# A change to a kernel

A Trainium2 kernel in raw Bass. Each change is traced through the code before it is run; then its result is given, and at the end why.

## The inputs

The reference program's inputs, by name, type and shape:

~~~text
x: float32 [6250, 160]
src: int32 [100000]
dst: int32 [100000]
edge_attr_10: float32 [100000, 10]
edge_attr_12: float32 [100000, 12]
edge_attr_3: float32 [100000, 3]
edge_attr_4: float32 [100000, 4]
edge_attr_64: float32 [100000, 64]
edge_attr_8: float32 [100000, 8]
node_vec1: float32 [6250, 1]
node_vec1_n2: float32 [6250, 1]
node_vec1_n3: float32 [6250, 1]
L0_gnn_W_sc0: float32 [64, 64]
L0_gnn_W_sc1: float32 [32, 32]
L0_gnn_W_l1_0: float32 [64, 64]
L0_gnn_W_l1_1: float32 [32, 32]
L0_gnn_W_fc1: float32 [12, 100]
L0_gnn_W_fc2: float32 [100, 192]
L0_gnn_W_l2_0: float32 [96, 64]
L0_gnn_W_l2_1: float32 [96, 32]
L1_gnn_Ws_sc_a: float32 [64, 64]
L1_gnn_Wv_sc_a: float32 [32, 32]
L1_gnn_Ws_sc_c: float32 [64, 64]
L1_gnn_Wv_sc_c: float32 [32, 32]
L1_gnn_Ws_l1_a: float32 [64, 64]
L1_gnn_Wv_l1_a: float32 [32, 32]
L1_gnn_Ws_l1_c: float32 [64, 64]
L1_gnn_Wv_l1_c: float32 [32, 32]
L1_gnn_W_fc1: float32 [10, 100]
L1_gnn_W_fc2: float32 [100, 192]
L1_gnn_Ws_l2_a: float32 [96, 96]
L1_gnn_Wv_l2_a: float32 [96, 96]
L1_gnn_Ws_l2_c: float32 [96, 96]
L1_gnn_Wv_l2_c: float32 [96, 96]
L1_gnn_Ws_l3: float32 [96, 64]
L1_gnn_Wv_l3: float32 [96, 32]
L2_gnn_W_skip0: float32 [64, 96]
L2_gnn_W_skip1: float32 [32, 32]
L2_gnn_W_nl0: float32 [64, 64]
L2_gnn_W_nl1: float32 [32, 32]
L2_gnn_W_fc1: float32 [64, 64]
L2_gnn_W_fc2: float32 [64, 224]
L2_gnn_W_out_s: float32 [96, 96]
L2_gnn_W_out_v: float32 [128, 32]
L3_gnn_sc_w0: float32 [64, 64]
L3_gnn_sc_w1: float32 [32, 32]
L3_gnn_lin1_w0: float32 [64, 64]
L3_gnn_lin1_w1: float32 [32, 32]
L3_gnn_fc_w1: float32 [8, 64]
L3_gnn_fc_w2: float32 [64, 192]
L3_gnn_lin2_w0: float32 [96, 64]
L3_gnn_lin2_w1: float32 [96, 32]
L3_gnn_lin3_w: float32 [96, 1]
~~~

## The kernel

This version passes the check below. Parts that the changes do not touch are left out, as marked.

~~~python
from contextlib import ExitStack
import numpy as np
import concourse.bass as bass
from concourse import mybir
F32 = mybir.dt.float32
I32 = mybir.dt.int32
BF16 = mybir.dt.bfloat16
U16 = mybir.dt.uint16
ALU = mybir.AluOpType
ACT = mybir.ActivationFunctionType
N = 6250
E = 100000
D = 160
BN = 123
NB = 51
NPAD = BN * NB
LAST = N - (NB - 1) * BN
EC = 782
EPAD = 128 * EC
NOKEY = NPAD - 1
G = 4
GE = 128 * G
NG = 252
ROWS = EPAD + GE
RA, RB = 36, 72
CHA, CHB = 34, 16
NCHA = EC // CHA
SB0, SB1 = 102, 144
SBU = (2, 0, 2, 0)
NT0 = 49
SLOOP = NT0 * sum(SBU)
assert SB0 + 2 * SLOOP + 2 * SB1 == EC and EC % CHA == 0
BLK, LAG = 4, 10
ND2, KT2 = 13, 3
NBK = -(-NB // BLK)
def chunks(c0, n):
    return [(c, min(CHB, c0 + n - c)) for c in range(c0, c0 + n, CHB)]
BCH = [chunks(0, SB0), chunks(SB0 + SLOOP, SB1), chunks(SB0 + 2 * SLOOP + SB1, SB1)]
BL0 = [SB0, SB0 + SLOOP + SB1]
MAGIC = 12582912.0
C_S, C_X = float(np.sin(np.pi / 8)), float(np.cos(np.pi / 8))
R3 = float(np.sqrt(3.0))
LAYERS = [
    dict(t="A", kf=12, c0=0, hid=100, wn=192, vb=96, ch=128, nch=3, scale=float(1 / np.sqrt(12.0)), fn=ACT.Silu),
    dict(t="A", kf=10, c0=12, hid=100, wn=192, vb=96, ch=128, nch=3, scale=1.0, fn=ACT.Silu),
    dict(t="B", kf=64, c0=0, hid=64, wn=224, vb=128, ch=120, nch=4, scale=1.0, fn=ACT.Relu),
    dict(t="A", kf=8, c0=22, hid=64, wn=192, vb=96, ch=128, nch=3, scale=float(1 / np.sqrt(8.0)), fn=ACT.Silu),
]
YC, SRCC, LOCC = 30, 34, 35
SHC, DSTC, LOCB, POSC = 64, 69, 70, 71
_INS = [
# ... lines 52 to 60 left out
def program(nc, A, out):
    ctx = ExitStack()
    with ctx:
        def sb(name, shape, dt=F32):
            return ctx.enter_context(nc.sbuf_tensor(name, shape, dt))
        def sem(name):
            return ctx.enter_context(nc.semaphore(name))
        TA = nc.dram_tensor("TA", (ROWS, RA), F32).ap()
        TB = nc.dram_tensor("TB", (ROWS, RB), F32).ap()
        PB = nc.dram_tensor("PB", (EPAD, RB - 64), F32).ap()
        HT = nc.dram_tensor("HT", (NPAD, D), F32).ap()
        SC = nc.dram_tensor("SC", (NPAD, 192), F32).ap()
        X = sb("X", [BN, NB, D])
        ACC = sb("ACC", [128, NB * 4 * BN])
        WK = sb("WK", [128, 11736])
        NP = WK[:, 8704:11736]
        PS = ctx.enter_context(nc.psum_tensor("PS", [128, 4096], F32))
        ident = sb("ident", [128, 128])
# ... lines 79 to 81 left out
        SA, SCC = sb("SA", [BN, NB]), sb("SCC", [BN, NB])
        STT = sb("STT", [BN, NB, 6])
        MV = sb("MV", [BN, NB, 2])
        VE, RS, NM = sb("VE", [BN, NB]), sb("RS", [BN, NB]), sb("NM", [BN, NB])
        ANG, KK, SN, CS = sb("ANG", [BN, NB]), sb("KK", [BN, NB]), sb("SN", [BN, NB]), sb("CS", [BN, NB])
        TI = [sb("TIA", [64, 256], I32), sb("TIB", [64, 256], I32)]
        BKO = [sb("BKOA", [128, 256]), sb("BKOB", [128, 256])]
        NIF = sb("NIF", [1, 1])
        NI = [sb("NIA", [1, 1], I32), sb("NIB", [1, 1], I32)]
        FLG = sb("FLG", [1, 1], I32)
        WS = [sb("WS0", [64, 128]), sb("WS1", [128, 128]), sb("WS2", [64, 160]), sb("WS3", [64, 128])]
        KV = [sb("KV0", [96, 192]), sb("KV1", [96, 2, 192]), sb("KV2", [96, 192]), sb("KV3", [96, 192])]
        F1 = [sb(f"F1_{l}", [p["kf"], p["hid"]]) for l, p in enumerate(LAYERS)]
        F2 = [sb(f"F2_{l}", [p["hid"], p["wn"]]) for l, p in enumerate(LAYERS)]
        OS = [ACC[0:96, 24000 + o:24000 + o + n] for o, n in ((0, 64), (64, 128), (192, 96), (288, 64))]
        OV = [ACC[0:p, 24352 + o:24352 + o + n] for o, n, p in ((0, 32, 96), (32, 64, 96), (96, 32, 128), (128, 32, 96))]
        OS[1], OV[1] = (t.rearrange("p (a n) -> p a n", a=2) for t in (OS[1], OV[1]))
        WO = [sb(f"WO{l}", [p["ch"], p["nch"], (160, 320, 192, 160)[l]]) for l, p in enumerate(LAYERS)]
        L3W = sb("L3W", [96, 1])
        ZERO = sb("ZERO", [128, 1])
        RSC = sb("RSC", [128, 2])
        def wk(a, n, p=128):
            return WK[0:p, a:a + n]
        keyA, keyB = wk(0, EC).bitcast(I32), wk(EC, EC).bitcast(I32)
        nxt = wk(2 * EC, EC).bitcast(I32)
# ... lines 107 to 110 left out
        PX = ACC[:, 0:EC * (RB - 64)].rearrange("p (c f) -> p c f", f=RB - 64)
# ... lines 112 to 117 left out
        LT, ONE = NP[:, 0:128], NP[:, 128:256]
        CNT, INC, OFF = (NP[:, 256 + i * NB:256 + (i + 1) * NB] for i in range(3))
        CF = NP[:, 410:411]
        GI, CMP, BASF = NP[:, 640:896], NP[0:NB, 896:1152], NP[:, 1152:1408]
        GRP, DD, DDB, NGF = NP[0:NB, 411:412], NP[0:NB, 412:413], NP[0:NB, 1408:1536], NP[0:1, 413:414]
        ICC = NP[0:NB, 414:415]
        at = 0
        def take(n, p=128):
            nonlocal at
            v = WK[0:p, at:at + n]
            at += n
            return v
        TT = [take(G * RB) for _ in range(4)]
        GB = [take(G * D).rearrange("p (t f) -> p t f", t=G) for _ in range(2)]
        ET = [take(GE) for _ in range(2)]
        HH = [take(GE) for _ in range(2)]
        OH = [take(G * BN).rearrange("p (t f) -> p t f", t=G) for _ in range(2)]
        MS = [take(G * 480) for _ in range(2)]
        tq = [take(G * 32).rearrange("p (t f) -> p t f", t=G) for _ in range(2)]
        tu = [take(G * 32).rearrange("p (t f) -> p t f", t=G) for _ in range(2)]
        ty = [take(G * 64).rearrange("p (t f) -> p t f", t=G) for _ in range(1)] * 2
        tt_ = [take(G * 64).rearrange("p (t f) -> p t f", t=G) for _ in range(1)] * 2
        tp = [take(G * 96).rearrange("p (t c f) -> p t c f", t=G, c=3) for _ in range(1)] * 2
        tw = take(G * 160).rearrange("p (t c f) -> p t c f", t=G, c=5)
        tx = take(G * 96).rearrange("p (t c f) -> p t c f", t=G, c=3)
        assert at <= 11736, at
        SL = [tw.rearrange("p t c f -> p (t c f)")[:, i * 2 * RB:(i + 1) * 2 * RB] for i in range(4)]
        stageM = [WK[:, 5464 + i * CHB * RB:5464 + (i + 1) * CHB * RB] for i in range(2)]
        h = [NP[0:BN, i * 160:(i + 1) * 160] for i in range(4)]
        hT = [NP[:, 640 + i * 384:1024 + i * 384].rearrange("p (a n) -> p a n", a=3) for i in range(2)]
        EV = [NP[0:BN, 1408 + i * 352:1760 + i * 352] for i in range(2)]
        SK = [NP[0:BN, 2112 + i * 192:2304 + i * 192] for i in range(2)]
        OUTB = WK[0:BN, 0:NB * D].rearrange("p (j d) -> p j d", j=NB)
        SB = 10
        SK3 = [WK[0:BN, NB * D + i * SB * D:NB * D + (i + 1) * SB * D].rearrange("p (j d) -> p j d", j=SB) for i in range(2)]
        OO = [WK[0:BN, 2432 + i * 192:2624 + i * 192] for i in range(2)]
        SG = [WK[0:BN, 2816 + i * 96:2912 + i * 96] for i in range(2)]
        FP = [WK[0:BN, 3008 + i * 160:3168 + i * 160] for i in range(2)]
        hz = [WK[0:BN, 3328 + i * 320:3648 + i * 320] for i in range(2)]
        RW = [NP[0:96, 1856 + i * 96:1952 + i * 96] for i in range(4)]
        RWT = [NP[0:96, 2368 + i * 96:2464 + i * 96] for i in range(4)]
        RW3s, RW3v = NP[0:96, 2880:2944], NP[0:96, 2944:2976]
        def bank(i, n=512, p=128):
            return PS[0:p, i * 512:i * 512 + n]
        psW = [PS[:, i * 1024:(i + 1) * 1024].rearrange("p (t f) -> p t f", t=G) for i in range(2)]
        psH, psT = bank(4), bank(5)
        psA = [bank(6), bank(7)]
        psN = [bank(0), bank(1)]
        psO = [bank(i) for i in (2, 3, 0, 1)]
        psC = [bank(4), bank(5)]
        nT, nR = [bank(4), bank(5)], [bank(6), bank(7)]
        s_key, s_x, s_ld, s_w, s_ws, s_sh = (sem(n) for n in ("s_key", "s_x", "s_ld", "s_w", "s_ws", "s_sh"))
        s_g, s_gm = sem("s_g"), sem("s_gm")
        s_d, s_a, s_p = sem("s_d"), sem("s_a"), sem("s_p")
        s_zf = sem("s_zf")
        s_cn, s_cp, s_pos, s_bk = sem("s_cn"), sem("s_cp"), sem("s_pos"), sem("s_bk")
        s_sq, s_sqd, s_shd = sem("s_sq"), sem("s_sqd"), sem("s_shd")
        s_fl, s_gc, s_gi, s_gd, s_gq, s_rk = (sem(n) for n in ("s_fl", "s_gc", "s_gi", "s_gd", "s_gq", "s_rk"))
        s_nx, s_tb, s_free, s_tab = sem("s_nx"), sem("s_tb"), sem("s_free"), sem("s_tab")
# ... lines 177 to 182 left out
        s_hd = [[sem(f"s_hd{l}{i}") for i in range(2)] for l in range(4)]
        s_oo, s_xo, s_wz, s_wo, s_pa, s_ox, s_tl = (sem(n) for n in ("s_oo", "s_xo", "s_wz", "s_wo", "s_pa", "s_ox", "s_tl"))
        s_sk = [[sem(f"s_sk{l}{i}") for i in range(2)] for l in (2, 3)]
        s_o, s_sg, s_hz = sem("s_o"), sem("s_sg"), sem("s_hz")
        s_an, s_sn = sem("s_an"), sem("s_sn")
        s_az, s_le, s_out = sem("s_az"), sem("s_le"), sem("s_out")
        s_go, s_pe, s_sp = sem("s_go"), sem("s_pe"), sem("s_sp")
        s_rt, s_rc, s_rp = sem("s_rt"), sem("s_rc"), sem("s_rp")
        class Edge:
            def __init__(self, l):
                self.L = [sem(f"e{l}_L{i}") for i in range(4)]
                self.G = [sem(f"e{l}_G{i}") for i in range(2)]
                self.T, self.E, self.F1, self.S, self.F2, self.M, self.A, self.V, self.D, self.N = (
                    sem(f"e{l}_{n}") for n in ("T", "E", "F1", "S", "F2", "M", "A", "V", "D", "N"))
        EG = [Edge(l) for l in range(4)]
        block = ctx.enter_context(nc.Block())
        NKEYS = 2
        loads = []
        def kron(l, a, col, W):
            t = KV[l][:, a, :] if l == 1 else KV[l][:, :]
            for c in range(3):
                loads.append((t[32 * c:32 * c + 32, col + 32 * c:col + 32 * c + 32], W))
        w = A
        loads += [(WS[0][:, 0:64], w["L0_gnn_W_l1_0"]), (WS[0][:, 64:128], w["L0_gnn_W_sc0"])]
# ... lines 207 to 227 left out
        places = []
        for l, p in enumerate(LAYERS):
            ns = 96 if l == 2 else 64
            for a in range(2 if l == 1 else 1):
                o_s = OS[l][:, a, :] if l == 1 else OS[l]
                o_v = OV[l][:, a, :] if l == 1 else OV[l]
                blocks = [(0, 96, a * 160, ns, o_s)]
                blocks += [(96 + c * p["vb"], p["vb"], a * 160 + ns + 32 * c, 32, o_v) for c in range(3)]
                for f0, m, col, nn, src in blocks:
                    for k in range(p["nch"]):
                        x0, x1 = max(f0, k * p["ch"]), min(f0 + m, (k + 1) * p["ch"])
                        if x0 < x1:
                            places.append((WO[l][x0 - k * p["ch"]:x1 - k * p["ch"], k, col:col + nn],
                                           src[x0 - f0:x1 - f0, :]))
        def ended(lo, t):
            j = t - 1 if lo == 2 else t
            return j // BLK if 0 <= j < NB and (j % BLK == BLK - 1 or j == NB - 1) else None
        def htile(l, j):
            return slice(j * BN, (j + 1) * BN)
        @block.sync
        def _(eng):
            eng.dma_start(keyA, A["keya"].rearrange("(p c) -> p c", p=128)).then_inc(s_key, 16)
            eng.dma_start(nxt, A["keyn"].rearrange("(p c) -> p c", p=128)).then_inc(s_nx, 16)
            eng.dma_start(keyB, A["keyb"].rearrange("(p c) -> p c", p=128)).then_inc(s_key, 16)
# ... lines 252 to 265 left out
            for c in range(0, EC, CHA):
                if k >= 2:
                    eng.wait_ge(s_free, k - 1)
                eng.dma_start(stage[k % 2][:, 0:CHA * RA], v[:, c * RA:(c + CHA) * RA]).then_inc(s_stg[k % 2], 16)
                k += 1
            eng.wait_ge(s_tb, 1)
            eng.dma_start(PB.rearrange("(p c) f -> p (c f)", p=128), ACC[:, 0:EC * (RB - 64)]).then_inc(s_px, 16)
            eng.wait_ge(s_px, 16)
            ev = A["eb"].rearrange("(p c) f -> p c f", p=128)
            pv = PB.rearrange("(p c) f -> p c f", p=128)
            def rows_b(t, c, m, sm):
                st = t[:, 0:m * RB].rearrange("p (c f) -> p c f", f=RB)
                eng.dma_start(st[:, :, 0:64], ev[:, c:c + m, :] if isinstance(c, int) else ev[:, bass.ds(c, m), :])\
                   .then_inc(sm, 16)
                eng.dma_start(st[:, :, 64:RB], pv[:, c:c + m, :] if isinstance(c, int) else pv[:, bass.ds(c, m), :])\
                   .then_inc(sm, 16)
# ... lines 282 to 289 left out
            def put(j):
                eng.wait_ge(s_xo, NB * 3 + j + 1)
                r = BN if j < NB - 1 else LAST
                eng.dma_start(out[j * BN:j * BN + r, :], X[0:r, j, :]).then_inc(s_out, 16)
            for l, p in enumerate(LAYERS):
                e, b = EG[l], 0 if p["t"] == "A" else 1
                R, T = (RA, TA) if b == 0 else (RB, TB)
# ... lines 297 to 300 left out
                if l:
                    eng.wait_ge(s_le, l)
                eng.wait_ge(s_bk, NKEYS)
                n = eng.value_load(NI[b][0:1, 0:1], min_val=NT0 + 1, max_val=NG // 4 - 1)
                def load(i, u):
                    eng.wait_ge(e.M, i * 4 + (u + 1))
                    if l == 2:
                        eng.wait_ge(e.N, i * 4 + (u + 1))
                    r = eng.value_load(TI[b][32:33, bass.ds(i * 4 + (u + 1), 1)], min_val=0, max_val=EPAD)
                    eng.dma_start(TT[u][:, 0:G * R], T[bass.ds(r, GE), :].rearrange("(p t) f -> p (t f)", t=G))\
                       .then_inc(e.L[u], 16)
                if l < 2:
                    def slot(i, u):
                        if not isinstance(i, int) or l:
                            eng.wait_ge(s_bs[u], i * (16 * SBU[u]) + 16 * SBU[u] * NT0 * l)
                            eng.sem_inc(s_sp, 1)
                        rows_b(SL[u], i * sum(SBU) + (BL0[l] + sum(SBU[:u])), SBU[u], s_bl[u])
                    for u in range(4):
                        load(0, u)
                    eng.wait_ge(s_xn, NB * (l + 1))
                    for i in range(2):
                        eng.wait_ge(s_hd[l][i], 16 * (NB - NB // 2 if i == 0 else NB // 2))
                    for u in (0, 2):
                        slot(0, u)
# ... lines 325 to 360 left out
        def _(eng):
# ... lines 362 to 369 left out
            eng.wait_ge(s_g, 8)
            eng.memset(ident[:, :], 0.0).then_inc(s_g, 1)
            eng.memset(LT, 1.0).then_inc(s_g, 1)
            eng.wait_ge(s_g, 10)
# ... lines 374 to 382 left out
            eng.iota(iota1[:, :], [[1, BN]], base=1, channel_multiplier=0,
                     allow_small_or_imprecise_dtypes=True).then_inc(s_g, 1)
            eng.iota(GI[:, :], [[1, 256]], base=-1, channel_multiplier=0,
                     allow_small_or_imprecise_dtypes=True).then_inc(s_gm, 1)
            k = 0
            def fill(st, sl):
                eng.tensor_copy(st[:, :, SRCC:SRCC + 1].bitcast(I32), keyB[:, sl].unsqueeze(2)).then_inc(s_prep, 1)
                eng.tensor_scalar(st[:, :, LOCC:LOCC + 1], keyA[:, sl].unsqueeze(2), 1.0, None, ALU.add).then_inc(s_prep, 1)
            def place(T, ps, st, sm):
                for q in range(st.shape[1]):
                    eng.indirect_dma_start(out=T[:, :], out_offset=bass.IndirectOffsetOnAxis(ap=ps(q), axis=0),
                                           in_=st[:, q, :], in_offset=None).then_inc(sm, 16)
# ... lines 395 to 438 left out
            for l, p in enumerate(LAYERS):
# ... lines 440 to 453 left out
                m = 32 if l >= 2 else 16
                eng.wait_ge(s_hd[l][0], m * (NB - NB // 2))
                eng.wait_ge(s_hd[l][1], m * (NB // 2))
                def gather(i, u):
                    idx = TT[u][:, 0:G * R].rearrange("p (t f) -> p t f", t=G)
                    eng.wait_ge(e.L[u], i * 16 + 16)
                    eng.wait_ge(e.M, i * 4 + (u + 3))
                    eng.sem_inc(s_go, 1)
                    for t in range(G):
                        eng.indirect_dma_start(
                            out=GB[u % 2][:, t, :], out_offset=None, in_=HT[:, :],
                            in_offset=bass.IndirectOffsetOnAxis(ap=idx[:, t, vc:vc + 1].bitcast(I32), axis=0))\
                           .then_inc(e.G[u % 2], 16)
                def scatter(i, u):
                    r = SBU[u]
                    st = SL[u][:, 0:r * RB].rearrange("p (c f) -> p c f", f=RB)
                    eng.wait_ge(s_bl[u], i * 32 + (32 * NT0 * l + 32))
                    eng.sem_inc(s_go, 1)
                    place(TB, lambda q: st[:, q, POSC:POSC + 1].bitcast(I32), st, s_bs[u])
# ... lines 473 to 482 left out
        def _(eng):
# ... lines 484 to 486 left out
            for b in range(NKEYS):
# ... lines 488 to 490 left out
                if b == 0:
                    eng.matmul(psO[1][:, 72:73], ONE, CF, start=True, stop=True)
                eng.matmul(psO[1][0:NB, 64:65], CNT, ONE[:, 0:1], start=True, stop=True).then_inc(s_cp, 1)
                eng.wait_ge(s_gc, b + 1)
                eng.matmul(psC[1][0:NB, 0:1], LT[0:NB, 0:NB], GRP, start=True, stop=True)
                eng.matmul(psC[1][:, 1:2], ONE[0:NB, :], GRP, start=True, stop=True).then_inc(s_gi, 1)
                eng.wait_ge(s_gd, b + 1)
                eng.matmul(psC[0][:, 0:256], ONE[0:NB, :], CMP, start=True, stop=True)
                eng.matmul(psC[0][:, 256:512], DDB, CMP, start=True, stop=True).then_inc(s_gq, 1)
            eng.wait_ge(s_w, 16 * len(loads))
            for i in range(4):
# ... lines 502 to 508 left out
            def phase(lo, ln):
# ... lines 510 to 564 left out
                if lo is not None:
                    eng.wait_ge(s_wo, 16 * len(places))
                if lo == 3:
                    for j in range(NB):
# ... lines 569 to 583 left out
            for l, p in enumerate(LAYERS):
# ... lines 585 to 588 left out
                R = RA if b == 0 else RB
# ... lines 590 to 593 left out
                def edge_t(i, u, d):
                    u2, c = (u + d) % 4, (u + d) // 4
                    ef = TT[u2][:, 0:G * R].rearrange("p (t f) -> p t f", t=G)
                    eng.wait_ge(e.L[u2], i * 16 + (16 * c + 16))
                    if not (isinstance(i, int) and i * 4 + u + d == 0):
                        eng.wait_ge(e.E, i * 4 + (u + d))
                    eng.sem_inc(s_pe, 1)
                    for t in range(G):
                        m = eng.transpose(psT[0:kf_, t * 128:(t + 1) * 128], ef[:, t, p["c0"]:p["c0"] + kf_], ident[:, :])
                    m.then_inc(e.T, 1)
                def edge_f1(i, u, d):
                    q = (u + d) % 2
                    eng.wait_ge(e.E, i * 4 + (u + d + 1))
                    if not (isinstance(i, int) and i * 4 + u + d == 0):
                        eng.wait_ge(e.S, i * 4 + (u + d))
                    eng.sem_inc(s_pe, 1)
                    eng.matmul(psH[0:hid, :], F1[l][:, :], ET[q][0:kf_, :], start=True, stop=True).then_inc(e.F1, 1)
                def edge_f2(i, u, d):
                    q = (u + d) % 2
                    eng.wait_ge(e.S, i * 4 + (u + d + 1))
                    eng.wait_ge(e.M, i * 4 + (u + d + 3))
                    for t in range(G):
                        m = eng.matmul(psW[q][:, t, 0:wn], HH[q][0:hid, t * 128:(t + 1) * 128], F2[l][:, :],
                                       start=True, stop=True)
                    m.then_inc(e.F2, 1)
                def edge_a(i, u):
                    q = u % 2
                    ms = MS[q][:, 0:G * nm].rearrange("p (t f) -> p t f", t=G)
                    eng.wait_ge(e.M, i * 4 + (u + 5))
                    if l == 2:
                        eng.wait_ge(e.N, i * 4 + (u + 5))
                    eng.wait_ge(e.V, i * 4 + (u + 1))
                    for k in range(nch):
                        for t in range(G):
                            m = eng.matmul(psA[q][0:ch, k * BN:(k + 1) * BN], ms[:, t, k * ch:(k + 1) * ch], OH[q][:, t, :],
                                           start=(t == 0), stop=(t == G - 1))
                    m.then_inc(e.A, 1)
# ... lines 631 to 636 left out
                eng.wait_ge(s_az, l + 1)
                eng.matmul(psA[1][0:ch, 0:nch * BN], ACC[0:1, 0:ch], ACC[0:1, 0:nch * BN], start=True, stop=True).then_inc(e.A, 1)
                with eng.Fori(0, n) as i:
                    for u in range(4):
                        edge_f2(i, u, 1)
                        edge_f1(i, u, 2)
                        edge_a(i, u)
                        edge_t(i, u, 3)
                eng.wait_ge(e.T, n * 4 + 3)
                eng.wait_ge(e.F1, n * 4 + 2)
                eng.wait_ge(e.F2, n * 4 + 1)
                eng.wait_ge(e.E, n * 4 + (2 if l == 2 else 3))
                eng.wait_ge(e.S, n * 4 + 2)
                eng.wait_ge(s_le, l + 1)
                phase(l, l + 1 if l < 3 else None)
        @block.scalar
        def _(eng):
            own = 0
            eng.wait_ge(s_sq, 1)
            eng.activation(bq, bq, ACT.Sqrt, scale=1.0 / 3.0).then_inc(s_sqd, 1)
            def phase(lo, ln):
                def root(k):
                    eng.wait_ge(s_ve, ln * NBK + k + 1)
                    sl = slice(k * BLK, min(NB, (k + 1) * BLK))
                    eng.activation(VE[:, sl], VE[:, sl], ACT.Sqrt).then_inc(s_sd, 1)
# ... lines 662 to 674 left out
                def evac(j):
                    base = ln * NB
                    eng.wait_ge(s_po, base + j + 1)
                    if j >= 2:
                        eng.wait_ge(s_hd[ln][j % 2], (32 if ln >= 2 else 16) * (j // 2))
                    if base + j >= 2:
                        eng.wait_ge(s_xn, base + j - 1)
                    w = 352 if ln == 2 else 320
                    eng.activation(EV[j % 2][:, 0:w], nR[j % 2][0:BN, 0:w], ACT.Copy,
                                   scale=Z1[:, j:j + 1] if ln in (0, 3) else 1.0).then_inc(s_ev, 1)
                def store(j):
                    eng.wait_ge(s_ev, ln * NB + j + 1)
                    eng.dma_start(HT[htile(ln, j), :], EV[j % 2][:, 0:160]).then_inc(s_hd[ln][j % 2], 16)
                    if ln >= 2:
                        k = 192 if ln == 2 else 160
                        eng.dma_start(SC[htile(ln, j), 0:k], EV[j % 2][:, 160:160 + k]).then_inc(s_hd[ln][j % 2], 16)
                def gate(j):
                    eng.wait_ge(s_o, j + 1)
                    if j >= 2:
                        eng.wait_ge(s_xo, 2 * NB + j - 1)
                    eng.activation(SG[j % 2], OO[j % 2][:, 0:96], ACT.Sigmoid).then_inc(s_sg, 1)
                def clear(j):
                    if j == 0:
                        eng.wait_ge(s_wz, 5)
                        if lo == 1:
                            a = NB * LAYERS[1]["nch"] * BN
                            eng.activation(ACC[:, a:], ZERO[:, :].to_broadcast([128, NB * BN]), ACT.Copy)
                    eng.wait_ge(s_oo, lo * NB + j + 1)
                    m = LAYERS[lo]["nch"] * BN
                    x = eng.activation(ACC[:, j * m:(j + 1) * m], ZERO[:, :].to_broadcast([128, m]), ACT.Copy)
                    if j == NB - 1:
                        x.then_inc(s_az, 1)
                def spare(j):
                    eng.wait_ge(s_oo, lo * NB + j + 1)
                    eng.activation(OUTB[:, j, :], psO[j % 4][0:BN, 0:160], ACT.Copy).then_inc(s_ox, 1)
                if lo == 3:
                    eng.wait_ge(s_tl, 1)
# ... lines 712 to 736 left out
            for l, p in enumerate(LAYERS):
                kf_, hid, vb = p["kf"], p["hid"], p["vb"]
                base = l * NB
                e, b = EG[l], 0 if p["t"] == "A" else 1
                eng.wait_ge(s_bk, NKEYS)
                n = eng.value_load(NI[b][0:1, 0:1], min_val=NT0 + 1, max_val=NG // 4 - 1)
                def edge_e(i, u, d):
                    eng.wait_ge(e.T, i * 4 + (u + d + 1))
                    if not (isinstance(i, int) and i * 4 + u + d < 2):
                        eng.wait_ge(e.F1, i * 4 + (u + d - 1))
                    eng.activation(ET[(u + d) % 2][0:kf_, :], psT[0:kf_, :], ACT.Copy).then_inc(e.E, 1)
                def edge_s(i, u, d):
                    eng.wait_ge(e.F1, i * 4 + (u + d + 1))
                    if not (isinstance(i, int) and i * 4 + u + d < 2):
                        eng.wait_ge(e.F2, i * 4 + (u + d - 1))
                    eng.activation(HH[(u + d) % 2][0:hid, :], psH[0:hid, :], p["fn"], scale=p["scale"]).then_inc(e.S, 1)
                if l == 2:
                    eng.sem_inc(e.N, 4)
                edge_e(0, 0, 0)
                edge_e(0, 0, 1)
                if l != 2:
                    edge_e(0, 0, 2)
                edge_s(0, 0, 0)
                edge_s(0, 0, 1)
                def edge_n(i, u):
                    q = u % 2
                    tb = TT[u][:, 0:G * RB].rearrange("p (t f) -> p t f", t=G)
                    m4 = MS[q][:, 0:G * 480].rearrange("p (t f) -> p t f", t=G)
                    eng.wait_ge(e.D, i * (4 * ND2) + (u * ND2 + KT2))
                    for t in range(G):
                        for c in range(3):
                            m = eng.activation(m4[:, t, 96 + 128 * c:160 + 128 * c], tt_[q][:, t, :], ACT.Copy,
                                               scale=tb[:, t, SHC + c:SHC + c + 1])
                    m.then_inc(e.N, 1)
                with eng.Fori(0, n) as i:
                    for u in range(4):
                        if l == 2:
                            edge_n(i, u)
                            edge_e(i, u, 2)
                            edge_s(i, u, 2)
                        else:
                            edge_s(i, u, 2)
                            edge_e(i, u, 3)
# ... lines 780 to 782 left out
        def _(eng):
            own = 0
            def v(ins):
                nonlocal own
                own += 1
                ins.then_inc(s_d, 1)
                return own
            def w_(k=None):
                eng.wait_ge(s_d, own if k is None else k)
# ... lines 792 to 794 left out
            def rank(ps, b, sm):
                k = 0
                v_ = 0
                for q in range(NB):
                    t = (cum, kf)[q % 2]
                    eng.tensor_tensor_scan(t, masks[:, q, :], z16, OFF[:, q:q + 1], ALU.add, ALU.add).then_inc(sm, 1)
                    v_ += 1
                    eng.wait_ge(sm, v_)
                    eng.copy_predicated(pos, masks[:, q, :].bitcast(U16), t).then_inc(sm, 1)
                    v_ += 1
                eng.wait_ge(sm, v_)
                eng.tensor_copy(ps, pos).then_inc(s_pos, 1)
# ... lines 807 to 893 left out
            def mul(t, c):
                v(eng.tensor_scalar(t, t, float(c), None, ALU.mult))
# ... lines 896 to 915 left out
            for a in range(2):
                v(eng.tensor_scalar(OS[1][:, a, :], psN[1][0:96, a * 96:a * 96 + 64], RSC[0:96, 0:1], C_X / 4, ALU.mult, ALU.mult))
                v(eng.tensor_scalar(OV[1][:, a, :], psN[1][0:96, a * 96 + 64:a * 96 + 96], C_X / 4, None, ALU.mult))
            eng.wait_ge(s_x, 64)
            v(eng.tensor_tensor(SA[:, :], Z1, Z3[:, :], ALU.mult))
            v(eng.tensor_tensor(SCC[:, :], Z2, Z3[:, :], ALU.mult))
            w_()
            eng.sem_inc(s_ws, 1)
            def phase(lo, ln):
                if ln is not None:
                    eng.sem_inc(EG[ln].M, 4)
                    eng.sem_inc(EG[ln].V, 1)
                    eng.sem_inc(EG[ln].A, 1)
                def stats(k):
                    js = range(k * BLK, min(NB, (k + 1) * BLK))
                    sl = slice(js[0], js[-1] + 1)
                    if lo is not None:
                        eng.wait_ge(s_xo, lo * NB + js[-1] + 1)
                    for j in js:
                        v(eng.bn_stats(STT[:, j, :], X[:, j, :]))
                    w_()
                    for j in js:
                        v(eng.bn_aggr(MV[:, j, :], STT[:, j, :]))
                    w_()
                    eng.tensor_scalar(VE[:, sl], MV[:, sl, 1], 1e-5, None, ALU.add).then_inc(s_ve, 1)
                def norm(k):
                    sl = slice(k * BLK, min(NB, (k + 1) * BLK))
                    eng.wait_ge(s_sd, ln * NBK + k + 1)
                    v(eng.reciprocal(RS[:, sl], VE[:, sl]))
                    w_()
                    eng.scalar_tensor_tensor(out=NM[:, sl], in0=MV[:, sl, 0], scalar=-1.0, in1=RS[:, sl],
                                             op0=ALU.mult, op1=ALU.mult).then_inc(s_st, 1)
                def hscale(j):
                    eng.wait_ge(s_h, NB + j + 1)
                    if j >= 2:
                        eng.wait_ge(s_tp, NB + j - 1)
                    for c0, m in ((0, 64), (64, 96)):
                        o = hz[j % 2][:, 2 * c0:2 * c0 + 2 * m].rearrange("p (a f) -> p a f", a=2)
                        x = eng.tensor_tensor(o, h[j % 4][:, c0:c0 + m].unsqueeze(1).to_broadcast([BN, 2, m]),
                                              ZZ[:, :, j:j + 1].to_broadcast([BN, 2, m]), ALU.mult)
                    x.then_inc(s_hz, 1)
                def hcopy(j):
                    base = ln * NB
                    eng.wait_ge(s_tp, base + j + 1)
                    if base + j >= 2:
                        eng.wait_ge(s_po, base + j - 1)
                    t, o = hT[j % 2], nT[j % 2].rearrange("p (a n) -> p a n", a=4)
                    r, a = (128, 3) if ln == 1 else (64, 2)
                    eng.tensor_copy(t[0:r, 0, 0:BN], o[0:r, 0, 0:BN])
                    eng.tensor_copy(t[0:96, 1:a, 0:BN], o[0:96, 1:a, 0:BN]).then_inc(s_ht, 1)
                def xnode(j):
                    eng.wait_ge(s_ev, ln * NB + j + 1)
                    if ln < 2:
                        eng.tensor_tensor(X[:, j, :], X[:, j, :], EV[j % 2][:, 160:320], ALU.add).then_inc(s_xn, 1)
                    else:
                        eng.sem_inc(s_xn, 1)
# ... lines 972 to 996 left out
                def fin2(j):
                    eng.wait_ge(s_sg, j + 1)
                    o, s, f = OO[j % 2], SG[j % 2], FP[j % 2]
                    v(eng.tensor_tensor(f[:, 0:64], o[:, 0:64], s[:, 0:64], ALU.mult))
                    v(eng.tensor_tensor(f[:, 64:160].rearrange("p (c w) -> p c w", c=3),
                                        o[:, 96:192].rearrange("p (c w) -> p c w", c=3),
                                        s[:, 64:96].unsqueeze(1).to_broadcast([BN, 3, 32]), ALU.mult))
                    w_()
                    eng.tensor_tensor(X[:, j, :], X[:, j, :], f, ALU.add).then_inc(s_xo, 1)
# ... lines 1006 to 1057 left out
            for l, p in enumerate(LAYERS):
                vb = p["vb"]
                nm = 96 + 3 * vb
                base = l * NB
                e, b = EG[l], 0 if p["t"] == "A" else 1
                R = RA if b == 0 else RB
                yc, lc = (YC, LOCC) if b == 0 else (SHC, LOCB)
                eng.wait_ge(s_az, l + 1)
                eng.wait_ge(s_bk, NKEYS)
                n = eng.value_load(NI[b][0:1, 0:1], min_val=NT0 + 1, max_val=NG // 4 - 1)
                ch, na = p["ch"], p["nch"] * BN
                acc = ACC[0:ch, 0:NB * na].rearrange("p (j f) -> p j f", j=NB)
                ND = 10 if l != 2 else ND2
                def bucket(i, u):
                    return eng.value_load(TI[b][0:1, bass.ds(i * 4 + u, 1)], min_val=0, max_val=NB - 1)
                def add(i, u, q, j):
                    eng.wait_ge(e.A, i * 4 + (u + 2))
                    eng.tensor_tensor(acc[:, bass.ds(j, 1), :], acc[:, bass.ds(j, 1), :],
                                      psA[q][0:ch, 0:na].unsqueeze(1), ALU.add).then_inc(e.V, 1)
                with eng.Fori(0, n) as i:
                    for u in range(4):
                        q = u % 2
                        tb = TT[u][:, 0:G * R].rearrange("p (t f) -> p t f", t=G)
                        m4 = MS[q][:, 0:G * nm].rearrange("p (t f) -> p t f", t=G)
                        mv = m4[:, :, 96:nm].rearrange("p t (c f) -> p t c f", c=3)
                        e0 = GB[q][:, :, 0:64]
                        e1 = GB[q][:, :, 64:160].rearrange("p t (c f) -> p t c f", c=3)
                        W = psW[q]
                        done = 0
                        def op(ins):
                            nonlocal done
                            ins.then_inc(e.D, 1)
                            done += 1
                            return done
                        def need(k):
                            eng.wait_ge(e.D, i * (4 * ND) + (u * ND + k))
                        y1 = tb[:, :, yc + 1:yc + 4] if l != 2 else tb[:, :, yc:yc + 3]
                        y1b = y1.unsqueeze(3)
                        eng.wait_ge(e.L[u], i * 16 + 16)
                        eng.wait_ge(e.A, i * 4 + (u + 1))
                        op(eng.scalar_tensor_tensor(out=OH[q], in0=iota1[:, :].unsqueeze(1).to_broadcast([128, G, BN]),
                                                    scalar=BKO[b][:, bass.ds(i * 4 + (u + 1), 1)],
                                                    in1=tb[:, :, lc:lc + 1].to_broadcast([128, G, BN]),
                                                    op0=ALU.add, op1=ALU.is_equal))
                        eng.wait_ge(e.G[q], i * 128 + (u // 2 * 64 + 64))
                        if l != 2:
                            y0 = tb[:, :, yc:yc + 1]
                            need(1)
                            kp = op(eng.tensor_tensor(tp[q], e1, y1b.to_broadcast([128, G, 3, 32]), ALU.mult))
                            ky = op(eng.tensor_tensor(ty[q], e0, y0.to_broadcast([128, G, 64]), ALU.mult))
                            eng.wait_ge(e.F2, i * 4 + (u + 1))
                            kt = op(eng.tensor_tensor(tt_[q], W[:, :, 64:128], e0, ALU.mult))
                            ku = op(eng.tensor_tensor(tu[q], W[:, :, 128:160], y0.to_broadcast([128, G, 32]), ALU.mult))
                            j = bucket(i, u)
                            need(kp)
                            kq = op(eng.tensor_tensor(tq[q], tp[q][:, :, 0, :], tp[q][:, :, 1, :], ALU.add))
                            need(ky)
                            op(eng.tensor_tensor(m4[:, :, 0:64], W[:, :, 0:64], ty[q], ALU.mult))
# ... lines 1116 to 1123 left out
                            op(eng.engine_nop()) if False else None
                            eng.tensor_tensor(mv[:, :, :, 64:96], tu[q].unsqueeze(2).to_broadcast([128, G, 3, 32]),
                                              e1, ALU.mult).then_inc(e.M, 1)
                        else:
                            need(1)
                            kp = op(eng.tensor_tensor(tp[q], e1, y1b.to_broadcast([128, G, 3, 32]), ALU.mult))
                            eng.wait_ge(e.F2, i * 4 + (u + 1))
                            eng.wait_ge(e.N, i * 4 + (u + 4))
                            kt = op(eng.tensor_tensor(tt_[q], W[:, :, 64:128], e0, ALU.mult))
                            assert kt == KT2
                            kw = op(eng.tensor_tensor(tw[:, :, 0:3, :], e1,
                                                      W[:, :, 192:224].unsqueeze(2).to_broadcast([128, G, 3, 32]), ALU.mult))
                            op(eng.tensor_tensor(m4[:, :, 0:64], W[:, :, 0:64], e0, ALU.mult))
                            j = bucket(i, u)
                            need(kp)
                            kq = op(eng.tensor_tensor(tq[q], tp[q][:, :, 0, :], tp[q][:, :, 1, :], ALU.add))
                            need(kw)
                            kx = op(eng.tensor_copy(tw[:, :, 3:5, :], tw[:, :, 0:2, :]))
                            need(kq)
                            kr = op(eng.tensor_tensor(tq[q], tq[q], tp[q][:, :, 2, :], ALU.add))
                            need(kx)
# ... lines 1145 to 1162 left out
                eng.wait_ge(e.V, n * 4 + 1)
                eng.wait_ge(e.F1, n * 4 + 2)
                eng.wait_ge(e.F2, n * 4 + 1)
                eng.wait_ge(e.T, n * 4 + 3)
                if l < 2:
                    for u in (0, 2):
                        eng.wait_ge(s_bs[u], 16 * SBU[u] * NT0 * (l + 1))
                eng.tensor_tensor(acc[:, bass.ds(j, 1), :], acc[:, bass.ds(j, 1), :],
                                  psA[1][0:ch, 0:na].unsqueeze(1), ALU.add).then_inc(s_le, 1)
                eng.wait_ge(s_le, l + 1)
                phase(l, l + 1 if l < 3 else None)
def kernel(**inputs):
# ... lines 1175 to 1179 left out
    def rows(t, n):
        return _np.concatenate([t, _np.zeros((n - t.shape[0],) + t.shape[1:], t.dtype)])
    def key(t):
        return _np.concatenate([t, _np.full((EPAD - E,), NOKEY, t.dtype)])
# ... lines 1184 to 1197 left out
    for name in _INS:
        t = host[name]
        arrays[f"in_{name}"] = t
        args[name] = nc.dram_tensor(f"in_{name}", t.shape, _mybir.dt.from_np(t.dtype), kind="ExternalInput").ap()
    o = nc.dram_tensor("out_0", (N, D), _mybir.dt.float32, kind="ExternalOutput").ap()
# ... lines 1203 to 1208 left out
~~~

## The check

Each version is built for the chip and then run in the instruction-level simulator with its race detector on. The run must end, and the outputs must be finite and agree with the reference within bounds. A version can fail by a data race, a semaphore race, a deadlock, NaN or inf, wrong values, a read of memory that it has not written, or a refusal by the build. The simulator fills memory that was never written with NaN and refuses most reads of bytes that still belong to an earlier tile.

## Change 1, to the kernel above

~~~diff
--- before.py
+++ after.py
@@ -31,7 +31,7 @@
 SLOOP = NT0 * sum(SBU)
 assert SB0 + 2 * SLOOP + 2 * SB1 == EC and EC % CHA == 0
 BLK, LAG = 4, 10
-ND2, KT2 = 13, 3
+ND_, KT = (10, 10, 13, 13), 3
 NBK = -(-NB // BLK)
 def chunks(c0, n):
     return [(c, min(CHB, c0 + n - c)) for c in range(c0, c0 + n, CHB)]
@@ -92,6 +92,10 @@
         WS = [sb("WS0", [64, 128]), sb("WS1", [128, 128]), sb("WS2", [64, 160]), sb("WS3", [64, 128])]
         KV = [sb("KV0", [96, 192]), sb("KV1", [96, 2, 192]), sb("KV2", [96, 192]), sb("KV3", [96, 192])]
         F1 = [sb(f"F1_{l}", [p["kf"], p["hid"]]) for l, p in enumerate(LAYERS)]
+        FB = sb("FB", [48, 64], BF16)
+        FP3 = [sb(f"FP3_{i}", [8, 64], BF16) for i in range(3)]
+        FR = sb("FR", [8, 64])
+        identb = sb("identb", [128, 128], BF16)
         F2 = [sb(f"F2_{l}", [p["hid"], p["wn"]]) for l, p in enumerate(LAYERS)]
         OS = [ACC[0:96, 24000 + o:24000 + o + n] for o, n in ((0, 64), (64, 128), (192, 96), (288, 64))]
         OV = [ACC[0:p, 24352 + o:24352 + o + n] for o, n, p in ((0, 32, 96), (32, 64, 96), (96, 32, 128), (128, 32, 96))]
@@ -141,6 +145,9 @@
         tw = take(G * 160).rearrange("p (t c f) -> p t c f", t=G, c=5)
         tx = take(G * 96).rearrange("p (t c f) -> p t c f", t=G, c=3)
         assert at <= 11736, at
+        twf = tw.rearrange("p t c f -> p (t c f)")
+        XS = [twf[:, i * 96:(i + 1) * 96].bitcast(BF16).rearrange("p (t f) -> p t f", t=G) for i in range(4)]
+        XR = twf[:, 384:416].rearrange("p (t f) -> p t f", t=G)
         SL = [tw.rearrange("p t c f -> p (t c f)")[:, i * 2 * RB:(i + 1) * 2 * RB] for i in range(4)]
         stageM = [WK[:, 5464 + i * CHB * RB:5464 + (i + 1) * CHB * RB] for i in range(2)]
         h = [NP[0:BN, i * 160:(i + 1) * 160] for i in range(4)]
@@ -161,6 +168,7 @@
             return PS[0:p, i * 512:i * 512 + n]
         psW = [PS[:, i * 1024:(i + 1) * 1024].rearrange("p (t f) -> p t f", t=G) for i in range(2)]
         psH, psT = bank(4), bank(5)
+        psTb = bank(5).bitcast(BF16)
         psA = [bank(6), bank(7)]
         psN = [bank(0), bank(1)]
         psO = [bank(i) for i in (2, 3, 0, 1)]
@@ -192,8 +200,8 @@
             def __init__(self, l):
                 self.L = [sem(f"e{l}_L{i}") for i in range(4)]
                 self.G = [sem(f"e{l}_G{i}") for i in range(2)]
-                self.T, self.E, self.F1, self.S, self.F2, self.M, self.A, self.V, self.D, self.N = (
-                    sem(f"e{l}_{n}") for n in ("T", "E", "F1", "S", "F2", "M", "A", "V", "D", "N"))
+                self.T, self.E, self.F1, self.S, self.F2, self.M, self.A, self.V, self.D, self.N, self.X = (
+                    sem(f"e{l}_{n}") for n in ("T", "E", "F1", "S", "F2", "M", "A", "V", "D", "N", "X"))
         EG = [Edge(l) for l in range(4)]
         block = ctx.enter_context(nc.Block())
         NKEYS = 2
@@ -242,6 +250,8 @@
         def ended(lo, t):
             j = t - 1 if lo == 2 else t
             return j // BLK if 0 <= j < NB and (j % BLK == BLK - 1 or j == NB - 1) else None
+        for i, k in enumerate((0, 1, 2, 0, 1, 0)):
+            places.append((FB[8 * i:8 * i + 8, :], FP3[k][:, :]))
         def htile(l, j):
             return slice(j * BN, (j + 1) * BN)
         @block.sync
@@ -304,7 +314,7 @@
                 n = eng.value_load(NI[b][0:1, 0:1], min_val=NT0 + 1, max_val=NG // 4 - 1)
                 def load(i, u):
                     eng.wait_ge(e.M, i * 4 + (u + 1))
-                    if l == 2:
+                    if l >= 2:
                         eng.wait_ge(e.N, i * 4 + (u + 1))
                     r = eng.value_load(TI[b][32:33, bass.ds(i * 4 + (u + 1), 1)], min_val=0, max_val=EPAD)
                     eng.dma_start(TT[u][:, 0:G * R], T[bass.ds(r, GE), :].rearrange("(p t) f -> p (t f)", t=G))\
@@ -597,8 +607,16 @@
                     eng.wait_ge(e.L[u2], i * 16 + (16 * c + 16))
                     if not (isinstance(i, int) and i * 4 + u + d == 0):
                         eng.wait_ge(e.E, i * 4 + (u + d))
+                    if l == 3:
+                        if d == 3:
+                            eng.wait_ge(e.D, i * (4 * ND_[3]) + (u + 1) * ND_[3])
+                        else:
+                            eng.wait_ge(e.X, 1)
                     eng.sem_inc(s_pe, 1)
                     for t in range(G):
+                        if l == 3:
+                            m = eng.transpose(psTb[0:48, t * 128:(t + 1) * 128], XS[u2][:, t, :], identb[:, :])
+                            continue
                         m = eng.transpose(psT[0:kf_, t * 128:(t + 1) * 128], ef[:, t, p["c0"]:p["c0"] + kf_], ident[:, :])
                     m.then_inc(e.T, 1)
                 def edge_f1(i, u, d):
@@ -607,7 +625,11 @@
                     if not (isinstance(i, int) and i * 4 + u + d == 0):
                         eng.wait_ge(e.S, i * 4 + (u + d))
                     eng.sem_inc(s_pe, 1)
-                    eng.matmul(psH[0:hid, :], F1[l][:, :], ET[q][0:kf_, :], start=True, stop=True).then_inc(e.F1, 1)
+                    if l == 3:
+                        m = eng.matmul(psH[0:hid, :], FB[:, :], ET[q].bitcast(BF16)[0:48, 0:GE], start=True, stop=True)
+                    else:
+                        m = eng.matmul(psH[0:hid, :], F1[l][:, :], ET[q][0:kf_, :], start=True, stop=True)
+                    m.then_inc(e.F1, 1)
                 def edge_f2(i, u, d):
                     q = (u + d) % 2
                     eng.wait_ge(e.S, i * 4 + (u + d + 1))
@@ -620,7 +642,7 @@
                     q = u % 2
                     ms = MS[q][:, 0:G * nm].rearrange("p (t f) -> p t f", t=G)
                     eng.wait_ge(e.M, i * 4 + (u + 5))
-                    if l == 2:
+                    if l >= 2:
                         eng.wait_ge(e.N, i * 4 + (u + 5))
                     eng.wait_ge(e.V, i * 4 + (u + 1))
                     for k in range(nch):
@@ -645,7 +667,7 @@
                 eng.wait_ge(e.T, n * 4 + 3)
                 eng.wait_ge(e.F1, n * 4 + 2)
                 eng.wait_ge(e.F2, n * 4 + 1)
-                eng.wait_ge(e.E, n * 4 + (2 if l == 2 else 3))
+                eng.wait_ge(e.E, n * 4 + (2 if l >= 2 else 3))
                 eng.wait_ge(e.S, n * 4 + 2)
                 eng.wait_ge(s_le, l + 1)
                 phase(l, l + 1 if l < 3 else None)
@@ -744,33 +766,38 @@
                     eng.wait_ge(e.T, i * 4 + (u + d + 1))
                     if not (isinstance(i, int) and i * 4 + u + d < 2):
                         eng.wait_ge(e.F1, i * 4 + (u + d - 1))
-                    eng.activation(ET[(u + d) % 2][0:kf_, :], psT[0:kf_, :], ACT.Copy).then_inc(e.E, 1)
+                    if l == 3:
+                        m = eng.activation(ET[(u + d) % 2].bitcast(BF16)[0:48, 0:GE], psTb[0:48, 0:GE], ACT.Copy)
+                    else:
+                        m = eng.activation(ET[(u + d) % 2][0:kf_, :], psT[0:kf_, :], ACT.Copy)
+                    m.then_inc(e.E, 1)
                 def edge_s(i, u, d):
                     eng.wait_ge(e.F1, i * 4 + (u + d + 1))
                     if not (isinstance(i, int) and i * 4 + u + d < 2):
                         eng.wait_ge(e.F2, i * 4 + (u + d - 1))
                     eng.activation(HH[(u + d) % 2][0:hid, :], psH[0:hid, :], p["fn"], scale=p["scale"]).then_inc(e.S, 1)
-                if l == 2:
+                if l >= 2:
                     eng.sem_inc(e.N, 4)
                 edge_e(0, 0, 0)
                 edge_e(0, 0, 1)
-                if l != 2:
+                if l < 2:
                     edge_e(0, 0, 2)
                 edge_s(0, 0, 0)
                 edge_s(0, 0, 1)
                 def edge_n(i, u):
                     q = u % 2
-                    tb = TT[u][:, 0:G * RB].rearrange("p (t f) -> p t f", t=G)
-                    m4 = MS[q][:, 0:G * 480].rearrange("p (t f) -> p t f", t=G)
-                    eng.wait_ge(e.D, i * (4 * ND2) + (u * ND2 + KT2))
+                    R, y1 = (RB, SHC) if l == 2 else (RA, YC + 1)
+                    tb = TT[u][:, 0:G * R].rearrange("p (t f) -> p t f", t=G)
+                    m4 = MS[q][:, 0:G * (96 + 3 * vb)].rearrange("p (t f) -> p t f", t=G)
+                    eng.wait_ge(e.D, i * (4 * ND_[l]) + (u * ND_[l] + KT))
                     for t in range(G):
                         for c in range(3):
-                            m = eng.activation(m4[:, t, 96 + 128 * c:160 + 128 * c], tt_[q][:, t, :], ACT.Copy,
-                                               scale=tb[:, t, SHC + c:SHC + c + 1])
+                            m = eng.activation(m4[:, t, 96 + vb * c:160 + vb * c], tt_[q][:, t, :], ACT.Copy,
+                                               scale=tb[:, t, y1 + c:y1 + c + 1])
                     m.then_inc(e.N, 1)
                 with eng.Fori(0, n) as i:
                     for u in range(4):
-                        if l == 2:
+                        if l >= 2:
                             edge_n(i, u)
                             edge_e(i, u, 2)
                             edge_s(i, u, 2)
@@ -919,6 +946,14 @@
             eng.wait_ge(s_x, 64)
             v(eng.tensor_tensor(SA[:, :], Z1, Z3[:, :], ALU.mult))
             v(eng.tensor_tensor(SCC[:, :], Z2, Z3[:, :], ALU.mult))
+            v(eng.tensor_copy(identb[:, :], ident[:, :]))
+            v(eng.tensor_copy(FP3[0][:, :], F1[3][:, :]))
+            w_()
+            v(eng.tensor_tensor(FR[:, :], F1[3][:, :], FP3[0][:, :], ALU.subtract))
+            w_()
+            v(eng.tensor_copy(FP3[1][:, :], FR[:, :]))
+            w_()
+            v(eng.tensor_tensor(FP3[2][:, :], FR[:, :], FP3[1][:, :], ALU.subtract))
             w_()
             eng.sem_inc(s_ws, 1)
             def phase(lo, ln):
@@ -1067,7 +1102,26 @@
                 n = eng.value_load(NI[b][0:1, 0:1], min_val=NT0 + 1, max_val=NG // 4 - 1)
                 ch, na = p["ch"], p["nch"] * BN
                 acc = ACC[0:ch, 0:NB * na].rearrange("p (j f) -> p j f", j=NB)
-                ND = 10 if l != 2 else ND2
+                ND = ND_[l]
+                def parts(u):
+                    ef = TT[u][:, 0:G * RA].rearrange("p (t f) -> p t f", t=G)[:, :, 22:30]
+                    x = XS[u]
+                    hh = x[:, :, 0:24].rearrange("p t (a f) -> p t a f", a=3)
+                    mm = x[:, :, 24:40].rearrange("p t (a f) -> p t a f", a=2)
+                    return (lambda: eng.tensor_copy(hh, ef.unsqueeze(2).to_broadcast([128, G, 3, 8])),
+                            lambda: eng.tensor_tensor(XR, ef, x[:, :, 0:8], ALU.subtract),
+                            (lambda: eng.tensor_copy(mm, XR.unsqueeze(2).to_broadcast([128, G, 2, 8])),
+                             lambda: eng.tensor_tensor(x[:, :, 40:48], XR, x[:, :, 24:32], ALU.subtract)))
+                if l == 3:
+                    eng.wait_ge(s_hd[3][0], 32 * (NB - NB // 2))
+                    eng.wait_ge(s_hd[3][1], 32 * (NB // 2))
+                    for u in range(3):
+                        eng.wait_ge(e.L[u], 16)
+                        x0, x1, x2 = parts(u)
+                        for x in (x0, x1) + x2:
+                            v(x())
+                            w_()
+                    eng.sem_inc(e.X, 1)
                 def bucket(i, u):
                     return eng.value_load(TI[b][0:1, bass.ds(i * 4 + u, 1)], min_val=0, max_val=NB - 1)
                 def add(i, u, q, j):
@@ -1100,7 +1154,39 @@
                                                     in1=tb[:, :, lc:lc + 1].to_broadcast([128, G, BN]),
                                                     op0=ALU.add, op1=ALU.is_equal))
                         eng.wait_ge(e.G[q], i * 128 + (u // 2 * 64 + 64))
-                        if l != 2:
+                        if l == 3:
+                            y0 = tb[:, :, yc:yc + 1]
+                            u3 = (u + 3) % 4
+                            x0, x1, x2 = parts(u3)
+                            need(1)
+                            kp = op(eng.tensor_tensor(tp[q], e1, y1b.to_broadcast([128, G, 3, 32]), ALU.mult))
+                            eng.wait_ge(e.F2, i * 4 + (u + 1))
+                            eng.wait_ge(e.N, i * 4 + (u + 4))
+                            kt = op(eng.tensor_tensor(tt_[q], W[:, :, 64:128], e0, ALU.mult))
+                            assert kt == KT
+                            ky = op(eng.tensor_tensor(ty[q], e0, y0.to_broadcast([128, G, 64]), ALU.mult))
+                            ku = op(eng.tensor_tensor(tu[q], W[:, :, 128:160], y0.to_broadcast([128, G, 32]), ALU.mult))
+                            j = bucket(i, u)
+                            need(kp)
+                            kq = op(eng.tensor_tensor(tq[q], tp[q][:, :, 0, :], tp[q][:, :, 1, :], ALU.add))
+                            need(ky)
+                            op(eng.tensor_tensor(m4[:, :, 0:64], W[:, :, 0:64], ty[q], ALU.mult))
+                            need(kq)
+                            kr = op(eng.tensor_tensor(tq[q], tq[q], tp[q][:, :, 2, :], ALU.add))
+                            eng.wait_ge(e.L[u3], i * 16 + (16 * ((u + 3) // 4) + 16))
+                            eng.wait_ge(e.T, i * 4 + (u + 1))
+                            k0 = op(x0())
+                            need(kr)
+                            op(eng.tensor_tensor(m4[:, :, 64:96], W[:, :, 160:192], tq[q], ALU.mult))
+                            need(k0)
+                            k1 = op(x1())
+                            eng.tensor_tensor(mv[:, :, :, 64:96], tu[q].unsqueeze(2).to_broadcast([128, G, 3, 32]),
+                                              e1, ALU.mult).then_inc(e.M, 1)
+                            need(k1)
+                            k2 = op(x2[0]())
+                            need(k2)
+                            op(x2[1]())
+                        elif l != 2:
                             y0 = tb[:, :, yc:yc + 1]
                             need(1)
                             kp = op(eng.tensor_tensor(tp[q], e1, y1b.to_broadcast([128, G, 3, 32]), ALU.mult))
@@ -1130,7 +1216,7 @@
                             eng.wait_ge(e.F2, i * 4 + (u + 1))
                             eng.wait_ge(e.N, i * 4 + (u + 4))
                             kt = op(eng.tensor_tensor(tt_[q], W[:, :, 64:128], e0, ALU.mult))
-                            assert kt == KT2
+                            assert kt == KT
                             kw = op(eng.tensor_tensor(tw[:, :, 0:3, :], e1,
                                                       W[:, :, 192:224].unsqueeze(2).to_broadcast([128, G, 3, 32]), ALU.mult))
                             op(eng.tensor_tensor(m4[:, :, 0:64], W[:, :, 0:64], e0, ALU.mult))
~~~

### Trace

1. Hunks in order:
   - `ND_`, `KT` replace `ND2`, `KT2`.
   - New SBUF tensors `FB`, `FP3`, `FR`, `identb`.
   - Views `XS`, `XR` inside `tw`; `psTb` is a bf16 view of bank 5.
   - Semaphore `e.X` is added, and six `places` entries fill `FB`.
   - The sync load waits on `e.N` for l >= 2.
   - PE: layer 3 transposes `XS`, multiplies by `FB`, and waits on D, X and N.
   - ACT: a bf16 copy out of bank 5, and `edge_n` for layer 3.
   - DVE: weight splits, `parts`, a prologue for tiles 0..2, and a new layer 3 body.

2. Does the D count match? The layer 3 ops are OH 1, kp 2, kt 3, ky 4, ku 5, kq 6, m4 low 7, kr 8, k0 9, m4 64:96 10, k1 11, k2 12, final subtract 13. `ND_[3]` is 13 and `KT` is 3. ACT waits D >= 52i+13u+3, which is kt. PE waits 52i+13(u+1), which is the final subtract of step k.

3. Layout of `tw`. TT ends at 1152, GB 2432, ET 3456, HH 4480, OH 5464, MS 9304, tq 9560, tu 9816, ty 10072, tt_ 10328, tp 10712, so `tw` is 10712..11352. Each XS has 96 words = 192 bf16 = 4x48, and the four end at word 384. XR is words 384..416. Nothing overlaps inside, and the layer 3 branch never writes `tw` otherwise.

4. Who else holds those bytes? In NP terms XS and XR are 2008..2424. `EV[1]` is 1760..2112, of which layer 3 evacuates 320 words, to 2080. That meets XS[0]. ACT's store DMAs read it, and DVE first runs `eng.wait_ge(s_hd[3][1], 32 * (NB // 2))`: 25 tiles, two DMAs each, 800. The even side is 26x32. Both are full totals. `SK` (2112..2496) is consumed in the previous phase; its consumer is left out.

5. Are all 48 columns written? `hh` writes 0:24, `mm` 24:40, the last op 40:48. XR is written before use, with `need(k0)`, `need(k1)`, `need(k2)` between dependent ops. In the prologue `w_()` follows each op. Those waits matter, since the Trainium skill's VectorE page says the drain does not make a same-engine read-after-write safe.

6. Arithmetic: x is hi,hi,hi,mid,mid,lo; FB rows are F0,F1,F2,F0,F1,F0. That gives hi(F0+F1+F2)+mid(F0+F1)+lo F0. The dropped terms are about 2^-24 relative. `ef` is 22:30, the old `c0`, `kf` range.

7. XS reuse. DVE step k writes tile k+3 into XS[(k-1)%4] after T >= k+1; tile k-1's transpose already gives T >= k. Step 0 writes XS[3], fresh. Step 1 writes XS[0] after T >= 2. The last step writes tile 4n+2 after T >= 4n.
   The load wait at u=1 is L[0] >= 16i+32, tile 4i+4; at u=0 it is L[3] >= 16i+16, tile 4i+3. The old PE `edge_t` already consumed through tile 4n+2, so those loads exist.

8. Is there a cycle? Sync load of tile m needs M and N >= m+1. Both start at 4, so tiles 0..3 load once DVE enters the phase and ACT enters layer 3. DVE waits L[0..2], then raises X. PE transposes tiles after X; ACT's `edge_e` 0 and 1 follow.
   In step k, DVE needs F2 >= k+1 (PE step k-1) and N >= k+4 (`edge_n` k-1), then issues kt. ACT `edge_n` k runs, then `edge_e` on tile k+2 (T >= k+3, made in PE step k-1 or its prologue). PE f1(k+2) waits E >= k+3, then `edge_a` waits M and N >= k+5, then `edge_t` k+3 waits D of step k. DVE's load for tile k+3 needs only M and N >= k+4, from step k-1. The printed waits close no cycle. The PE prologue is left out, but `e.T` n*4+3, F1 n*4+2 and F2 n*4+1 fix its counts.

9. Epilogue: ACT produces 2+4n E counts, matching `n * 4 + (2 if l >= 2 else 3)`. The remaining transposed tile is never copied, which is harmless.

10. `tt_` is single-buffered. DVE rewrites it after N >= k+4, so ACT's reads of step k-1 are done. MS[q] is written by ACT after D of kt, behind DVE's A >= k+1, which covers `edge_a` k-2. ACT writes 96+96c..160+96c, DVE the 64:96 part of each block; `edge_a` waits both M and N. `SHC`/`YC + 1` and R are chosen per layer.

11. TT[u] reuse: DVE reads tile k+3 in x0 and x1 before step k's M. Its overwriting load waits for step k+3. ACT's scalar reads are covered by the new N wait.

12. `tu` is read by the last mv op with no `need(ku)`. Is that stale? `need(k0)` waits for count 9 and ku is 5, so it is covered. `ty` has `need(ky)`.

13. Does the new branch lose the bucket `add`? The old branch's omitted part holds eight lines. Its D count shows 7 there against 10 in total, so three ops plus waits fill them. The `add` call most plausibly stands in the omitted common tail. The lines do not show it.

14. Legality. The bf16 transpose writes bf16 to PSUM. The skill's PSUM page says transposes write the input dtype, and that pairs land correctly with unit step, even runs and 4-byte starts; 128-column runs at 256-byte steps satisfy it. Output is 1024 bytes, inside bank 5. ACT reads bf16 from PSUM and writes SBUF, both allowed. The matmul is bf16 by bf16, K=48, from partition 0. ET as bf16 is 1024 wide; 512 are used.

15. `FB` is filled by DMAs in `places`, counted by `s_wo`, and PE waits `16 * len(places)` in every phase before layer 3. The issuing lines are left out. `FP3` is finished before `sem_inc(s_ws, 1)`. `identb` reads ident and `F1[3]`; DVE has already consumed PE results (`psN`) that lie behind `s_w`, while its `s_g` ordering is not printed.

16. Space in bytes: ACC 100368, X 32640, WK 46944, WO 10752, F2 3200, F1 1312, KV 3840, WS 2176, TI and BKO 4096, ident 512, the BN statistics 3468, small ones 32, sum 209340. New: FB 128, FP3 384, FR 256, identb 256, together 1024, giving 210364. The limit is about 208 KiB (about 212,800), leaving about 2,400 for the tensors of lines 79 to 81. iota1 is 492 and the Z tensors look like about 612. It fits if those are as small as their uses suggest.

17. After the loop, `SK3[1]` (9760..11360) covers XS. DVE waits `e.T` n*4+3 before raising `s_le`, so a load behind `s_le` is safe. Its exact gate is left out.

18. Forecast: no printed line yields a fault. The riskiest new access is DVE's XS write over `EV[1]`, closed by the `s_hd[3]` waits; next is XS reuse, closed by `eng.wait_ge(e.T, i * 4 + (u + 1))`. Residual risk lies in the unseen gates and the tight SBUF total. The version is expected to pass.

Verdict before the run: it passes the check (chance of passing: 77 in 100).

### Result

The version passed the check.

## Why change 1 passed

A near version failed with a data race:

~~~text
RaceCondition: Single-core race (core 0)
WRITE(WK) without proper synchronization with prior op READ(WK) that updates s_hd31 to 800, but this WRITE only waited on s_hd31 >= 768. The prior op is SDMA packets on HWDGE queue of Activation (qActDynamicHW) engines 0,1,2 (#303 on engine 0).
Prior Instruction I-12372 : ACT DMACopy out=[dt.float32@SC_set+1157184:[[192, 123], [1, 160]]] in=[dt.float32@WK_set+10624:[[11736, 123], [1, 160]]] queue=qActDynamicHW mode=Copy oob_is_err=True cce_op=AluOpType.bypass single_packet=False ant_dge_precooked=True  update:S[s_hd31]+=16
[cut]
~~~

From that version to this one:

~~~diff
--- before.py
+++ after.py
@@ -1114,4 +1114,6 @@
                              lambda: eng.tensor_tensor(x[:, :, 40:48], XR, x[:, :, 24:32], ALU.subtract)))
                 if l == 3:
+                    eng.wait_ge(s_hd[3][0], 32 * (NB - NB // 2))
+                    eng.wait_ge(s_hd[3][1], 32 * (NB // 2))
                     for u in range(3):
                         eng.wait_ge(e.L[u], 16)
~~~

The easiest place to break is the first write of the new prologue. `tw` starts at WK word 10712, so `XS[0]` is words 10712..10808. `EV[1]` is words 10464..10816, and the last odd node tile's store to `SC` reads its columns 160:320, words 10624..10784. The two share 10712..10784 on 123 partitions.

DVE learns through `s_ev` that ACT filled `EV[1]`, not that tile 49's stores have read it. For tile 49, ACT's `evac` waits `s_hd[3][1]` for 32 x 24 = 768. That covers earlier stores, not tile 49's own, which bring the count to 800. The near version's message says exactly this: the pending read raises `s_hd31` to 800, and the write waited only for 768. The message names the reader; that the write is the prologue's copy into `XS[0]` follows from the addresses and from the two added lines.

`eng.wait_ge(s_hd[3][1], 32 * (NB // 2))` waits for 25 x 32 = 800 before `x0()`. `e.L` reports table loads and carries no such order. In the kernel before the change, layer 3's first writes over the EV area came after the `e.G` wait, and the gathers behind it wait for both full `s_hd` totals.

The deciding rule comes from the message and the code. The DMA page agrees: only the full completion count shows that a transfer has finished.

On a chip. No chip run of this version is shown, and a pass in the simulator leaves that open.

The trace in hindsight. The forecast was right. Step 4 decided it: `EV[1]` meets XS[0], and DVE waits for 800 first. The near run confirms it.

Step 15 is false in two places. "`identb` reads ident and `F1[3]`": it reads only `ident`, and `FP3[0]` reads `F1[3]`. "in every phase before layer 3": the wait stands under `if lo is not None`, so of the phases before layer 3 only those with lo 0, 1 and 2 have it.

Step 13 guessed where `add` stands, and steps 8, 15, 16 and 17 leaned partly on left-out lines. The pass settles, for the checker, that the SBUF total fits, that `FB` is loaded in time, and that the unseen gates and counts hold.

To carry over. When a change makes an engine write earlier in scratch that aliases a DMA's source buffer, compute the shared words and require a wait for that DMA's full final count; the semaphore that says the buffer was filled, or a wait one tile's stores short such as 768 of 800, does not cover the last read.
